# A change to a kernel

A Trainium2 kernel in raw Bass. Each change is traced through the code before it is run; then its result is given, and at the end why.

## The inputs

From the reference program:

~~~python
kernel_name = 'mk_seq_preln_d1_jaxref_r4_e4fe8c'
~~~

The reference program's inputs, by name, type and shape:

~~~text
L0_attn_src: float32 [32, 512, 256]
L0_attn_in_proj_w: float32 [768, 256]
L0_attn_in_proj_b: float32 [768]
L0_attn_out_w: float32 [256, 256]
L0_attn_out_b: float32 [256]
L0_attn_lin1_w: float32 [1024, 256]
L0_attn_lin1_b: float32 [1024]
L0_attn_lin2_w: float32 [256, 1024]
L0_attn_lin2_b: float32 [256]
L0_attn_ln1_g: float32 [256]
L0_attn_ln1_b: float32 [256]
L0_attn_ln2_g: float32 [256]
L0_attn_ln2_b: float32 [256]
L0_ffn_router_w: float32 [256, 8]
L0_ffn_w1: float32 [256, 1024]
L0_ffn_b1: float32 [1024]
L0_ffn_w2: float32 [1024, 256]
L0_ffn_b2: float32 [256]
~~~

## The kernel

This version passes the check below. Parts that the changes do not touch are left out, as marked.

~~~python
import math
from contextlib import ExitStack
import concourse.bass as bass
from concourse import mybir
F32 = mybir.dt.float32
F32R = mybir.dt.float32r
ACT = mybir.ActivationFunctionType
ALU = mybir.AluOpType
AX = mybir.AxisListType
P = 128
HL = ((0, 0), (0, 1), (1, 0))
EPS = 1e-5
# ... lines 13 to 15 left out
def build(nc, x, wqk, wv, wo, w1, w2, f1, f2, wr, bqk, bl1, bf1, rows, gb, ident_in, lomask_in, out):
    B, S, D = x.shape
    H = 16
    HD = D // H
    KT = D // P
    FT = w1.shape[2] // P
    NE = wr.shape[2]
    CH = S // P
    HALF = H // 2
    G = 16
    T = 4 * G
    ES = 8
    assert (S, D, H * CH, FT, B >= 4) == (512, 256, T, 8, True)
    ctx = ExitStack()
    with ctx:
        def sb(name, shape, dt=F32):
            return ctx.enter_context(nc.sbuf_tensor(name, shape, dt))
        def sem(name):
            return ctx.enter_context(nc.semaphore(name))
        Wqk = sb("Wqk", [P, 2, KT, 2 * D], F32R)
        Wv = sb("Wv", [P, 2, KT, D], F32R)
        Wo = sb("Wo", [P, 2, KT, D], F32R)
        W1 = sb("W1", [P, 2, KT, FT * P], F32R)
        W2 = sb("W2", [P, 2, FT, D], F32R)
        F1 = sb("F1", [P, 2, KT, FT * P], F32R)
        F2 = sb("F2", [P, 2, FT, D], F32R)
        Wr = sb("Wr", [P, 2, KT, NE], F32R)
        wr_raw = sb("wr_raw", [P, KT, NE])
# ... lines 44 to 46 left out
        rows_s = sb("rows_s", [P, D], F32R)
        ones = sb("ones", [P, P], F32R)
        lomask = sb("lomask", [P, 1])
        gains = sb("gains", [P, 4, D])
        ident = sb("ident", [P, P])
        xa = sb("xa", [P, CH, D])
        ares = sb("ares", [P, CH, D])
        y1 = sb("y1", [P, CH, D])
        x1 = sb("x1", [P, CH, D])
        aT = sb("aT", [P, 2, KT, S], F32R)
        nT = sb("nT", [P, 2, KT, S], F32R)
        rows_raw = ares[:, 0, :]
        rows_hi = nT[:, 0, 0, 0:D]
        qkhl = sb("qkhl", [P, 2, 2, S], F32R)
        qst = sb("qst", [P, H // 2, S], F32R)
        kst = sb("kst", [P, H // 2, S], F32R)
        v = sb("v", [P, CH, H, HD])
        vpad = sb("vpad", [P, 2, 4, 2 * HD])
        E = sb("E", [P, ES, S])
        praw = sb("praw", [P, S])
        g = sb("g", [P, FT, S])
        hs = sb("hs", [P, 2, 2, S], F32R)
        negmax = sb("negmax", [P, T])
        Z = sb("Z", [P, G, 4])
        rZ = sb("rZ", [P, 2, 4])
        stats = sb("stats", [P, 4, CH, 6])
        mv = sb("mv", [P, 4, CH, 2])
        veps = sb("veps", [P, 4, CH])
# ... lines 75 to 80 stand in the diff
        re = sb("re", [P, CH, NE])
        rsum = sb("rsum", [P, CH])
        rinv = sb("rinv", [P, CH])
        rp = sb("rp", [P, CH, 2])
        rps = sb("rps", [P, CH])
        rpi = sb("rpi", [P, CH])
        rq = sb("rq", [P, CH, 2])
        wsum = sb("wsum", [P, CH])
        SB = [ctx.enter_context(nc.psum_tensor(f"score{j}", [P, S], F32)) for j in range(4)]
# ... lines 90 to 95 stand in the diff
        s_carried = sem("waits_carried")
        s_w = sem("weights_loaded")
        s_scaled = sem("weights_scaled")
        s_whi = sem("weights_hi")
        s_wlo = sem("weights_lo")
        s_rows = sem("bias_rows_split")
        s_zero = sem("rows_zeroed")
        s_const = sem("constants_set")
        s_x = sem("x_loaded")
        s_x0 = sem("x_reloaded")
        s_st = [sem(f"ln{n}_stats") for n in range(4)]
        s_ag = [sem(f"ln{n}_mean_var") for n in range(4)]
        s_ve = [sem(f"ln{n}_eps_added") for n in range(4)]
        s_rs = [sem(f"ln{n}_rstd") for n in range(4)]
        s_nm = [sem(f"ln{n}_normed") for n in range(4)]
# ... lines 111 to 116 left out
        s_qklo = sem("qk_lo")
        s_scr = [sem(f"scratch_written{h}") for h in range(2)]
        s_stk = [sem(f"stacks_loaded{h}") for h in range(2)]
        s_vp = sem("v_projected")
        s_v = sem("v_ready")
        s_score = sem("scored")
        s_max = sem("max_found")
        s_exp = sem("exp_done")
        s_rz = sem("z_inverted")
        s_vpad = sem("vpad_ready")
        s_pv = sem("pv_added")
# ... lines 128 to 130 left out
        s_f2 = sem("lin2_slot_used")
        s_r2 = sem("lin2_residual_added")
# ... lines 133 to 135 left out
        s_nt = sem("nT_transposed")
        s_nthi = sem("nT_hi")
        s_ntlo = sem("nT_lo")
        s_rt = sem("router_logits")
        s_rc = sem("router_vector_steps")
        s_re = sem("router_exp")
        s_rq = sem("router_weight_steps")
        s_pc = sem("pow_constants_set")
# ... lines 144 to 150 left out
        s_pg = sem("attention_gelu")
        s_phi = sem("attention_hi")
        s_plo = sem("attention_lo")
        s_op = sem("out_projected")
# ... lines 155 to 158 left out
        s_l1 = sem("lin1_tile")
        s_l1g = sem("lin1_gelu")
        stage = [
            (x1[:].rearrange("p c d -> p (c d)"), Wqk, 2 * D * KT, wqk),
            (y1[:].rearrange("p c d -> p (c d)")[:, 0:KT * D], Wv, KT * D, wv),
            (y1[:].rearrange("p c d -> p (c d)")[:, KT * D:2 * KT * D], Wo, KT * D, wo),
            (g[:].rearrange("p c d -> p (c d)")[:, 0:2048], W1, 2048, w1),
            (g[:].rearrange("p c d -> p (c d)")[:, 2048:4096], W2, 2048, w2),
            (E[:].rearrange("p c d -> p (c d)")[:, 0:2048], F1, 2048, f1),
            (E[:].rearrange("p c d -> p (c d)")[:, 2048:4096], F2, 2048, f2),
            (wr_raw[:].rearrange("p c d -> p (c d)"), Wr, KT * NE, wr),
        ]
        NW = len(stage)
        N_LOADS = NW + 3 + 4 + 2 + 8
# ... lines 173 to 188 stand in the diff
                if rest == 0 and (gr, at) in PLACES:
                    yield PLACES[gr, at]
        def head_of(gr, j):
            half, sc, par = gr // 8, gr % 8 // 2, gr % 2
            return half, sc, par, half * HALF + 2 * j + par
        def stages(i):
            if not isinstance(i, int):
                return True, True, True
            return i + 1 < B, 0 <= i < B, i >= 1
        def has_after(i):
            return not isinstance(i, int) or i + 2 < B
        def turns(eng, body):
            body(-1)
            body(0)
# ... lines 203 to 210 left out
        def _(sp):
            for raw, _w, n, src in stage:
                sp.dma_start(raw, src.rearrange("p a b -> p (a b)")).then_inc(s_w, 16)
# ... lines 214 to 216 left out
            for n in range(4):
                sp.dma_start(gains[:, n, :], gb[n:n + 1, :].to_broadcast([P, D])).then_inc(s_w, 16)
# ... lines 219 to 225 left out
            def body(i):
                nxt, cur, prv = stages(i)
                if prv:
                    reached(sp, s_store, 32 * (i - 1))
                    sp.dma_start(x1[:], x[i - 1].rearrange("(c p) d -> p c d", p=P)).then_inc(s_x0, 16)
                if nxt:
                    for half in range(2):
                        sp.wait_ge(s_qklo, 4 * (i + 1) + 2 * half + 1)
# ... lines 234 to 238 left out
                        sp.wait_ge(s_qklo, 4 * (i + 1) + 2 * half + 2)
# ... lines 240 to 242 left out
                    for half in range(2):
                        reached(sp, s_exp, T * i + 32 * (half + 1))
# ... lines 245 to 259 left out
                if prv:
                    dst = out[i - 1].rearrange("(c p) d -> p c d", p=P)
                    for pr in range(2):
                        sp.wait_ge(s_o, 4 * (i - 1) + 2 * pr + 2)
                        sp.dma_start(dst[:, 2 * pr:2 * pr + 2, :], x1[:, 2 * pr:2 * pr + 2, :]).then_inc(s_store, 16)
# ... lines 265 to 267 left out
        def _(pe):
# ... lines 269 to 271 left out
            def bias_row(dst, n, stop=True, shared=False):
                at = slice(32 * n, 32 * n + 2)
                return pe.matmul(dst, ones[at, :], rows_s[at, :], start=False, stop=stop, skip_group_check=shared)
            def transposes(bank, src):
                for kt in range(KT):
                    for c in range(2):
                        at = (kt * 2 + c) * P
                        mm = pe.transpose(bank[:, at:at + P], src[:, c, kt * P:(kt + 1) * P], ident[:])
                return mm
            def token_major(dst, src, c, w, n_bias):
                n = 0
                for kt in range(KT):
                    for a, b in HL:
                        pe.matmul(dst, src[:, a, kt, c * P:(c + 1) * P], w[:, b, kt, :], start=(n == 0), stop=False)
                        n += 1
                return bias_row(dst, n_bias)
            def feature_major(dst, src, w, m, kts=range(KT)):
                for kt in kts:
                    for a, b in HL:
                        mm = pe.matmul(dst, w[:, b, kt, m * P:(m + 1) * P], src[:, a, kt, :],
                                       start=(kt == 0 and (a, b) == HL[0]), stop=(kt == KT - 1 and (a, b) == HL[-1]))
                return mm
            def from_slot(k, pr, w, n_bias):
                for c in range(2):
                    dst = BL[pr][:, c * D:(c + 1) * D]
                    at = slice((2 * pr + c) * P, (2 * pr + c + 1) * P)
                    for a, b in HL:
                        mm = pe.matmul(dst, hs[:, k % 2, a, at], w[:, b, k, :],
                                       start=(k == 0 and c == 0 and (a, b) == HL[0]), stop=False, skip_group_check=True)
                    if k == FT - 1:
                        mm = bias_row(dst, n_bias, stop=(c == 1), shared=True)
                return mm
            def body(i):
                nxt, cur, prv = stages(i)
                m = i - 1
                def scores(t):
# ... lines 308 to 315 left out
                    else:
                        pe.wait_ge(s_exp, T * i + t - 3)
                    at = slice(64 * par, 64 * par + 64)
                    pe.matmul(SB[j][:], kst[at, h // 2, sc * P:(sc + 1) * P], qst[at, h // 2, :],
                              start=True, stop=True).then_inc(s_score, 1)
                def add_pv(gr):
                    half, sc, par, _ = head_of(gr, 0)
                    pe.wait_ge(s_vpad, G * i + gr + 1)
                    if gr == 0:
                        reached(pe, s_pg, 2 * i)
# ... lines 326 to 328 left out
                    for j in range(4):
                        mm = pe.matmul(PV[32 * j:32 * j + 32, :], vpad[:, par, j, :], E[:, (4 * gr + j) % ES, :],
                                       start=(gr % 8 == 0), stop=(gr % 8 == 7))
                    mm.then_inc(s_pv, 1)
                def other(kind, n):
                    if kind == "F" and prv:
# ... lines 335 to 337 left out
                        if k == 0:
                            reached(pe, s_o, 4 * (m - 1) + 2 * pr + 2)
                            if pr == 1 and cur:
                                pe.wait_ge(s_v, 2 * (i + 1))
                        mm = from_slot(k, pr, W2, 2)
                        if pr == 1:
                            mm.then_inc(s_f2, 1)
                    if kind == "A" and nxt:
                        pe.wait_ge(s_nm[0], 4 * (i + 1) + 2 * n + 2)
                        if n == 0:
                            reached(pe, s_n1g, 8 * (i - 1))
                            reached(pe, s_v, 2 * (i + 1))
                        else:
                            pe.wait_ge(s_atlo, 2 * (i + 1) + n)
                        transposes(QL, xa[:, 2 * n:2 * n + 2, :]).then_inc(s_at, 1)
                    if kind == "Q" and nxt:
                        job, part = n // 2, n % 2
                        if part == 0:
                            if job == 0:
                                pe.wait_ge(s_atlo, 2 * (i + 2))
                            else:
                                pe.wait_ge(s_qklo, 4 * (i + 1) + job)
                        tile = (0, 2, 1, 3)[job]
# ... lines 361 to 389 stand in the diff
                other("F", 0)
                other("F", 1)
                other("F", 2)
                for gr in range(G + 1):
                    for j in range(4):
                        if cur and gr + 1 < G:
                            scores(4 * gr + 4 + j)
                        if j == 1 and cur and gr >= 1:
                            add_pv(gr - 1)
                        at = (0, None, 1, 2)[j]
# ... lines 400 to 409 stand in the diff
                        pe.wait_ge(s_n1g, 8 * m + k - 3)
                    feature_major(FFN1_BANKS[k % 4][:], nT, F1, k).then_inc(s_n1, 1)
                def ffn2(k):
                    pe.wait_ge(s_n2lo, 8 * m + k + 1)
                    if k == 0:
                        pe.wait_ge(s_rc, 10 * m + 1)
                        if nxt:
                            pe.wait_ge(s_v, 2 * (i + 2))
                    from_slot(k, 0, F2, 3)
                    from_slot(k, 1, F2, 3).then_inc(s_n2, 1)
                def y1_transposes(pr):
                    pe.wait_ge(s_ya[0], 2 * i + pr + 1)
                    transposes(SB[pr], y1[:, 2 * pr:2 * pr + 2, :]).then_inc(s_yt, 1)
                def lin1(k):
                    if k == 0:
                        pe.wait_ge(s_ytlo, 2 * (i + 1))
                    if k == 2 and prv:
                        pe.wait_ge(s_n1g, 8 * (m + 1))
                    if k >= 4:
# ... lines 429 to 445 stand in the diff
                        ffn1(k)
                    ffn2(FT - 3)
                    if cur:
                        y1_transposes(0)
                    ffn2(FT - 2)
                elif cur:
                    y1_transposes(0)
                if cur:
                    y1_transposes(1)
                if prv:
                    ffn2(FT - 1)
                if cur:
                    for k in range(FT):
                        lin1(k)
            turns(pe, body)
        def tT_pair(tT, part, pr):
            return tT[:, part, :, 2 * pr * P:2 * (pr + 1) * P]
        def banked(bank):
            return bank[:].rearrange("p (k t) -> p k t", k=KT)
        @block.scalar
        def _(act):
            def body(i):
                nxt, cur, prv = stages(i)
                m = i - 1
                def evacuate(kind, n):
                    if kind == "A" and nxt:
                        act.wait_ge(s_at, 2 * (i + 1) + n + 1)
                        act.activation(tT_pair(aT, 0, n), banked(QL), ACT.Copy).then_inc(s_athi, 1)
                    if kind == "Q" and nxt and n % 2 == 1:
                        job = n // 2
                        act.wait_ge(s_qk, 4 * (i + 1) + job + 1)
                        if job < 2:
                            reached(act, s_scr[1], 80 * (i + 1))
                        else:
                            act.wait_ge(s_scr[0], 80 * (i + 2))
# ... lines 481 to 489 stand in the diff
                        if t % 4 == 0:
                            reached(act, s_pv, G * i - 1 + t // 4)
                        if t == 0:
                            reached(act, s_plo, 2 * i)
                    elif t % 4 == 0:
# ... lines 495 to 501 stand in the diff
                            act.wait_ge(s_pv, G * i + 8)
                            act.activation(praw[:], PV[:], ACT.Copy).then_inc(s_praw, 1)
                    for place in place_behind(t, 0):
                        evacuate(*place)
                def keep_v(pr):
                    if nxt:
                        act.wait_ge(s_vp, 2 * (i + 1) + pr + 1)
                        if pr == 0:
                            reached(act, s_vpad, G * (i + 1))
# ... lines 511 to 529 stand in the diff
                        act.wait_ge(s_n1, 8 * m + k + 1)
                        if k == 0:
                            act.wait_ge(s_f2lo, 8 * (m + 1))
                        act.activation(g[:, k, :], FFN1_BANKS[k % 4][:], ACT.Gelu_apprx_tanh,
                                       bias=bf1_c[:, k:k + 1]).then_inc(s_n1g, 1)
                if cur:
                    y1_hi(0)
                    y1_hi(1)
                    for k in range(FT):
                        act.wait_ge(s_l1, 8 * i + k + 1)
                        if prv:
                            act.wait_ge(s_n2lo, 8 * m + k + 1)
                        act.activation(g[:, k, :], SB[k % 4][:], ACT.Gelu, bias=bl1_c[:, k:k + 1]).then_inc(s_l1g, 1)
            act.wait_ge(s_const, 1)
            turns(act, body)
        @block.vector
        def _(dve):
# ... lines 547 to 550 left out
            dve.tensor_scalar(ones[:], ident[:], 0.0, 1.0, ALU.mult, ALU.add)
            q_cols = x1[:].rearrange("p c d -> p (c d)").rearrange("p (k n) -> p k n", k=KT)[:, :, 0:D]
            dve.tensor_scalar(q_cols, q_cols, 1.0 / math.sqrt(HD), None, ALU.mult).then_inc(s_scaled, 1)
            dve.tensor_scalar(bqk_c[:, 0:2], bqk_c[:, 0:2], 1.0 / math.sqrt(HD), None, ALU.mult).then_inc(s_scaled, 1)
            dve.tensor_scalar(stage[2][0], stage[2][0], 1.0 / math.sqrt(S), None, ALU.mult).then_inc(s_scaled, 1)
# ... lines 556 to 561 left out
            for k, (raw, w, n, _src) in enumerate(stage):
                dve.wait_ge(s_whi, k + 1)
                dve.tensor_tensor(flat(w, 1), raw, flat(w, 0).bitcast(F32), ALU.subtract).then_inc(s_wlo, 1)
            dve.wait_ge(s_rows, 1)
            dve.scalar_tensor_tensor(rows_s[:], rows_hi.bitcast(F32), lomask[:], rows_raw, ALU.mult,
                                     ALU.add).then_inc(s_rows, 1)
            dve.wait_ge(s_wlo, NW)
            def ln_stats(n, src, pr, chunks=2):
                for c in range(pr * chunks, (pr + 1) * chunks):
                    dve.bn_stats(stats[:, n, c, :], src[:, c, :]).then_inc(s_st[n], 1)
            def ln_aggr(n, elem, pr, chunks=2):
                for c in range(pr * chunks, (pr + 1) * chunks):
                    dve.wait_ge(s_st[n], 4 * elem + c + 1)
                    carrier(dve)
                    dve.bn_aggr(mv[:, n, c, :], stats[:, n, c, :]).then_inc(s_ag[n], 1)
            def stats0(elem):
                dve.wait_ge(s_x, 16 * (elem + 1))
                ln_stats(0, xa, 0, CH)
                ln_aggr(0, elem, 0, CH)
            stats0(0)
            def body(i):
                nxt, cur, prv = stages(i)
                m = i - 1
                def lo_part(kind, n):
                    if kind == "A" and nxt:
                        dve.wait_ge(s_athi, 2 * (i + 1) + n + 1)
                        dve.tensor_tensor(tT_pair(aT, 1, n), banked(QL), tT_pair(aT, 0, n).bitcast(F32),
                                          ALU.subtract).then_inc(s_atlo, 1)
                    if kind == "Q" and nxt and n % 2 == 1:
                        job = n // 2
                        tile = (0, 2, 1, 3)[job]
                        dve.wait_ge(s_qkhi, 4 * (i + 1) + job + 1)
# ... lines 594 to 603 stand in the diff
                def invert_z(gr):
                    dve.wait_ge(s_exp, T * i + 4 * gr + 4)
                    dve.reciprocal(rZ[:, gr % 2, :], Z[:, gr, :]).then_inc(s_rz, 1)
                def scale_v(gr):
                    half, sc, par, h0 = head_of(gr, 0)
                    if gr >= 2:
                        dve.wait_ge(s_pv, G * i + gr - 1)
                    else:
                        reached(dve, s_pv, G * i + gr - 1)
                    dve.wait_ge(s_rz, G * i + gr + 1)
                    if gr == 0:
                        dve.wait_ge(s_v, 2 * (i + 1))
                    dve.tensor_tensor(vpad[:, par, :, par * HD:(par + 1) * HD], v[:, sc, h0:h0 + 7:2, :],
                                      rZ[:, gr % 2, :].unsqueeze(2).to_broadcast([P, 4, HD]),
                                      ALU.mult).then_inc(s_vpad, 1)
                def add_lin2(pr):
# ... lines 620 to 631 stand in the diff
                    if prv and t in LN_AT:
                        step, n, pr = LN_AT[t]
                        if step == "add":
                            add_lin2(pr)
                        if step == "stats":
                            if n == 2:
                                dve.wait_ge(s_r2, 2 * m + pr + 1)
                            else:
                                dve.wait_ge(s_x1, 2 * m + pr + 1)
# ... lines 641 to 647 stand in the diff
                    dve.wait_ge(s_rc, 10 * m + 1)
                    carrier(dve)
                    for c in range(CH):
                        dve.max(rs[:, c, :], rl[:, c, :]).then_inc(s_rc, 1)
                    dve.wait_ge(s_rc, 10 * m + 5)
                    dve.tensor_tensor(rd[:], rs[:], rs[:, :, 0:1].to_broadcast([P, CH, NE]),
                                      ALU.subtract).then_inc(s_rc, 1)
                def router_weights():
                    dve.wait_ge(s_re, m + 1)
                    dve.reduce_sum(rsum[:], re[:], AX.X).then_inc(s_rc, 1)
                    dve.wait_ge(s_rc, 10 * m + 7)
                    dve.reciprocal(rinv[:], rsum[:]).then_inc(s_rc, 1)
                    dve.wait_ge(s_rc, 10 * m + 8)
                    dve.tensor_tensor(rp[:], re[:, :, 0:2], rinv[:].unsqueeze(2).to_broadcast([P, CH, 2]),
                                      ALU.mult).then_inc(s_rc, 1)
                    dve.wait_ge(s_rc, 10 * m + 9)
                    dve.reduce_sum(rps[:], rp[:], AX.X).then_inc(s_rc, 1)
                    dve.wait_ge(s_rc, 10 * m + 10)
                    dve.reciprocal(rpi[:], rps[:]).then_inc(s_rq, 1)
                    dve.wait_ge(s_rq, 3 * m + 1)
                    dve.tensor_tensor(rq[:], rp[:], rpi[:].unsqueeze(2).to_broadcast([P, CH, 2]),
                                      ALU.mult).then_inc(s_rq, 1)
                    dve.wait_ge(s_rq, 3 * m + 2)
                    dve.reduce_sum(wsum[:], rq[:], AX.X).then_inc(s_rq, 1)
                def ffn2_split(k):
# ... lines 673 to 678 stand in the diff
                    dve.wait_ge(s_n2hi, 8 * m + k + 1)
# ... lines 680 to 693 stand in the diff
                    if prv:
                        dve.wait_ge(s_nt, 2 * m + pr + 1)
                    at = slice(2 * pr, 2 * pr + 2)
                    dve.tensor_tensor(y1[:, at, :], SB[pr][:].rearrange("p (c d) -> p c d", c=2), ares[:, at, :],
                                      ALU.add).then_inc(s_r1, 1)
                    dve.wait_ge(s_r1, 2 * i + pr + 1)
                    ln_stats(1, y1, pr)
                    ln_aggr(1, i, pr)
                def y1_lo(pr):
                    dve.wait_ge(s_ythi, 2 * i + pr + 1)
                    dve.tensor_tensor(tT_pair(aT, 1, pr), banked(SB[pr]), tT_pair(aT, 0, pr).bitcast(F32),
                                      ALU.subtract).then_inc(s_ytlo, 1)
                def output(pr):
                    dve.wait_ge(s_n2, 8 * (m + 1))
                    for c in range(2 * pr, 2 * pr + 2):
                        dve.scalar_tensor_tensor(x1[:, c, :], BL[pr][:, (c % 2) * D:(c % 2 + 1) * D], wsum[:, c:c + 1],
                                                 x1[:, c, :], ALU.mult, ALU.add).then_inc(s_o, 1)
# ... lines 711 to 732 stand in the diff
            turns(dve, body)
# ... lines 734 to 740 stand in the diff
            pool.memset(veps[:], 1.0).then_inc(s_const, 1)
            pool.wait_ge(s_const, 1)
            def ln_rstd(n, elem, pr, chunks=2):
                at = slice(pr * chunks, (pr + 1) * chunks)
                pool.wait_ge(s_ag[n], 4 * elem + (pr + 1) * chunks)
                carrier(pool)
                units = CH // chunks
                pool.tensor_scalar(veps[:, n, at], mv[:, n, at, 1], EPS, None, ALU.add).then_inc(s_ve[n], 1)
                pool.tensor_scalar(negmean[:, n, at], mv[:, n, at, 0], -1.0, None, ALU.mult).then_inc(s_ve[n], 1)
                pool.wait_ge(s_ve[n], 2 * units * elem + 2 * pr + 2)
                for q in range(0, chunks, 2):
                    c = pr * chunks + q
                    pool.tensor_tensor(rstd[:, n, c:c + 2], veps[:, n, c:c + 2], half_c[:], ALU.pow).then_inc(s_rs[n], 1)
                pool.wait_ge(s_rs[n], 2 * elem + (pr + 1) * chunks // 2)
                carrier(pool)
            def norm(n, dst, src, c):
                pool.tensor_scalar(dst, src, negmean[:, n, c:c + 1], rstd[:, n, c:c + 1], ALU.add,
                                   ALU.mult).then_inc(s_nm[n], 1)
            def ln0(elem):
                ln_rstd(0, elem, 0, CH)
                for c in range(CH):
                    norm(0, xa[:, c, :], xa[:, c, :], c)
            ln0(0)
            def body(i):
                nxt, cur, prv = stages(i)
                m = i - 1
                def affine1(pr):
                    at = y1[:, 2 * pr:2 * pr + 2, :]
                    pool.wait_ge(s_nm[1], 4 * i + 2 * pr + 2)
                    gain = gains[:, 0:1, :].to_broadcast([P, 2, D])
                    shift = gains[:, 1:2, :].to_broadcast([P, 2, D])
                    pool.tensor_tensor(at, at, gain, ALU.mult).then_inc(s_ga[0], 1)
                    pool.wait_ge(s_ga[0], 2 * i + pr + 1)
                    pool.tensor_tensor(at, at, shift, ALU.add).then_inc(s_ya[0], 1)
                def lin2_split(k):
                    pool.wait_ge(s_l1g, 8 * m + k + 1)
                    if k >= 2:
# ... lines 778 to 783 stand in the diff
                    pool.tensor_tensor(hs[:, k % 2, 1, :], g[:, k, :], hs[:, k % 2, 0, :].bitcast(F32),
                                       ALU.subtract).then_inc(s_f2lo, 1)
                def ln1(pr):
                    ln_rstd(1, i, pr)
                    for c in range(2 * pr, 2 * pr + 2):
                        norm(1, y1[:, c, :], y1[:, c, :], c)
                    affine1(pr)
                def ln2(pr):
                    ln_rstd(2, m, pr)
                    for c in range(2 * pr, 2 * pr + 2):
                        norm(2, y1[:, c, :], y1[:, c, :], c)
                    at = slice(2 * pr, 2 * pr + 2)
                    pool.wait_ge(s_nm[2], 4 * m + 2 * pr + 2)
                    pool.tensor_tensor(y1[:, at, :], y1[:, at, :], gains[:, 2:3, :].to_broadcast([P, 2, D]),
# ... lines 798 to 800 left out
                    pool.tensor_tensor(x1[:, at, :], x1[:, at, :], y1[:, at, :], ALU.add).then_inc(s_x1, 1)
                def shift_x1(pr):
# ... lines 803 to 805 left out
                    pool.tensor_tensor(at, at, gains[:, 3:4, :].to_broadcast([P, 2, D]), ALU.add).then_inc(s_ya[1], 1)
                def ln3(pr):
                    ln_rstd(3, m, pr)
                    for c in range(2 * pr, 2 * pr + 2):
                        norm(3, y1[:, c, :], x1[:, c, :], c)
                if prv:
                    for k in range(FT):
                        lin2_split(k)
                    shift_x1(0)
                    shift_x1(1)
                    ln2(0)
                    ln2(1)
                    ln3(0)
                    ln3(1)
                if cur:
                    ln1(0)
                if nxt:
                    pool.wait_ge(s_nm[0], 4 * (i + 2))
                    reached(pool, s_r1, 2 * (i + 1))
                    carrier(pool)
# ... lines 826 to 831 stand in the diff
def kernel(L0_attn_src, L0_attn_in_proj_w, L0_attn_in_proj_b, L0_attn_out_w, L0_attn_out_b, L0_attn_lin1_w,
           L0_attn_lin1_b, L0_attn_lin2_w, L0_attn_lin2_b, L0_attn_ln1_g, L0_attn_ln1_b, L0_attn_ln2_g,
           L0_attn_ln2_b, L0_ffn_router_w, L0_ffn_w1, L0_ffn_b1, L0_ffn_w2, L0_ffn_b2):
    import numpy as np
    import concourse.bacc as bacc
    from concourse.bass_utils import run_bass_kernel_spmd
    def arr(a):
        return np.asarray(a)
    def tiles(w):
        k, n = w.shape
        return np.ascontiguousarray(w.reshape(k // P, P, n).transpose(1, 0, 2))
    def cols(b):
        return np.ascontiguousarray(b.reshape(-1, P).T)
# ... lines 845 to 849 left out
    arrays = {
        "x": np.ascontiguousarray(x),
        "wqk": tiles(w_in[:2 * d].T), "wv": tiles(w_in[2 * d:].T), "wo": tiles(arr(L0_attn_out_w).T),
        "w1": tiles(arr(L0_attn_lin1_w).T), "w2": tiles(arr(L0_attn_lin2_w).T),
# ... lines 854 to 860 left out
    aps = [nc.dram_tensor(f"in_{n}", a.shape, mybir.dt.from_np(a.dtype), kind="ExternalInput").ap()
           for n, a in arrays.items()]
    out = nc.dram_tensor("out", x.shape, F32, kind="ExternalOutput").ap()
# ... lines 864 to 866 left out
~~~

## The check

Each version is built for the chip and then run in the instruction-level simulator with its race detector on. The run must end, and the outputs must be finite and agree with the reference within bounds. A version can fail by a data race, a semaphore race, a deadlock, NaN or inf, wrong values, a read of memory that it has not written, or a refusal by the build. The simulator fills memory that was never written with NaN and refuses most reads of bytes that still belong to an earlier tile.

## Change 1, to the kernel above

~~~diff
--- before.py
+++ after.py
@@ -75,6 +75,7 @@
         negmean = sb("negmean", [P, 4, CH])
         rstd = sb("rstd", [P, 4, CH])
         half_c = sb("half_c", [P, 2])
+        e_c = sb("e_c", [P, CH, NE])
         rl = sb("rl", [P, CH, NE])
         rs = sb("rs", [P, CH, NE])
         rd = sb("rd", [P, CH, NE])
@@ -90,6 +91,7 @@
         PV = ctx.enter_context(nc.psum_tensor("pv", [P, S], F32))
         QL = ctx.enter_context(nc.psum_tensor("ql", [P, S], F32))
         BL = [ctx.enter_context(nc.psum_tensor(f"bl{j}", [P, S], F32)) for j in range(2)]
+        hs_parts = hs[:].rearrange("p k a t -> p a k t")
         FFN1_BANKS = (QL, SB[2], SB[3], PV)
         q_scr = nc.dram_tensor("q_scratch", [2, HALF, 2 * HD, S], F32, kind="Internal").ap()
         k_scr = nc.dram_tensor("k_scratch", [2, HALF, 3 * HD, S], F32, kind="Internal").ap()
@@ -173,16 +175,14 @@
         def carrier(eng):
             eng.sem_inc(s_carried, 1)
         PLACES = {(gr, at): w for gr, at, *w in (
-            (0, 2, "F", 3), (1, 0, "F", 4), (1, 1, "A", 0), (1, 2, "F", 5),
-            (2, 0, "F", 6), (2, 2, "F", 7), (3, 0, "F", 8), (3, 1, "A", 1), (3, 2, "F", 9),
-            (4, 0, "F", 10), (4, 2, "F", 11), (5, 0, "F", 12), (5, 2, "F", 13), (6, 0, "F", 14), (6, 2, "F", 15),
-            (7, 0, "Q", 0), (7, 2, "Q", 1), (8, 2, "Q", 2), (9, 0, "Q", 3), (10, 0, "Q", 4), (10, 2, "Q", 5),
-            (11, 2, "Q", 6), (12, 0, "Q", 7), (13, 0, "N", 0), (14, 0, "N", 1), (14, 1, "V", 0), (14, 2, "V", 1),
-            (15, 0, "R", 0), (15, 1, "R", 1), (15, 2, "R", 2), (16, 0, "R", 3), (16, 1, "V", 2), (16, 2, "V", 3))}
-        LN_AT = {33: ("add", 2, 0), 34: ("stats", 2, 0), 35: ("aggr", 2, 0),
-                 38: ("add", 2, 1), 39: ("stats", 2, 1), 40: ("aggr", 2, 1),
-                 44: ("stats", 3, 0), 45: ("aggr", 3, 0), 50: ("stats", 3, 1), 51: ("aggr", 3, 1)}
-        TAIL = 8
+            (0, 0, "A", 0), (0, 2, "F", 3), (1, 0, "F", 4), (1, 2, "A", 1), (2, 0, "F", 5), (2, 2, "F", 6),
+            (3, 0, "Q", 0), (3, 2, "Q", 1), (4, 0, "F", 7), (4, 2, "F", 8), (5, 0, "Q", 2), (5, 2, "Q", 3),
+            (6, 0, "F", 9), (6, 2, "F", 10), (7, 0, "F", 11), (7, 2, "F", 12), (8, 0, "Q", 4), (8, 2, "Q", 5),
+            (9, 0, "F", 13), (9, 2, "F", 14), (10, 0, "F", 15), (10, 2, "Q", 6), (11, 0, "Q", 7))}
+        LN_AT = {46: ("add", 2, 0), 47: ("stats", 2, 0), 48: ("aggr", 2, 0),
+                 50: ("add", 2, 1), 51: ("stats", 2, 1), 52: ("aggr", 2, 1),
+                 56: ("stats", 3, 0), 57: ("aggr", 3, 0), 64: ("stats", 3, 1), 65: ("aggr", 3, 1)}
+        TAIL = 2
         def place_behind(t, lag):
             for at in range(3):
                 gr, rest = divmod(t - lag - (2, 4, 5)[at], 4)
@@ -361,29 +361,28 @@
                         mm = feature_major(QL[:], aT, Wqk, tile, (part,))
                         if part == 1:
                             mm.then_inc(s_qk, 1)
-                    if kind == "N" and prv:
-                        pe.wait_ge(s_nm[3], 4 * m + 2 * n + 2)
-                        pe.wait_ge(s_r2, 2 * m + n + 1)
-                        transposes(BL[n], y1[:, 2 * n:2 * n + 2, :]).then_inc(s_nt, 1)
-                    if kind == "V" and nxt:
-                        bank = (QL, BL[1])[n // 2]
-                        if n == 0:
-                            pe.wait_ge(s_qklo, 4 * (i + 2))
-                        if n == 2 and prv:
-                            pe.wait_ge(s_ntlo, 2 * (m + 1))
-                        mm = token_major(bank[:, n % 2 * D:(n % 2 + 1) * D], aT, n, Wv, 0)
-                        if n % 2 == 1:
-                            mm.then_inc(s_vp, 1)
-                    if kind == "R" and prv:
-                        if n == 0:
-                            pe.wait_ge(s_ntlo, 2 * (m + 1))
-                        dst = BL[0][:, 2 * n * NE:2 * (n + 1) * NE].rearrange("p (r e) -> p r e", r=2)
+                def value(c):
+                    if c == 0:
+                        pe.wait_ge(s_qklo, 4 * (i + 2))
+                    if c == 2 and prv:
+                        pe.wait_ge(s_r2, 2 * (m + 1))
+                    mm = token_major((QL, BL[1])[c // 2][:, c % 2 * D:(c % 2 + 1) * D], aT, c, Wv, 0)
+                    if c % 2 == 1:
+                        mm.then_inc(s_vp, 1)
+                def ln3_transposes(n):
+                    pe.wait_ge(s_nm[3], 4 * m + 2 * n + 2)
+                    if cur:
+                        pe.wait_ge(s_exp, T * i + T - 1 + n)
+                    transposes(SB[2 + n], y1[:, 2 * n:2 * n + 2, :]).then_inc(s_nt, 1)
+                def router():
+                    pe.wait_ge(s_r2, 2 * (m + 1))
+                    for c in range(CH):
+                        dst = BL[0][:, 2 * c * NE:2 * (c + 1) * NE].rearrange("p (r e) -> p r e", r=2)
                         for kt in range(KT):
                             for a in range(2):
-                                mm = pe.matmul(dst, nT[:, a, kt, n * P:(n + 1) * P], Wr[:, :, kt, :],
+                                mm = pe.matmul(dst, nT[:, a, kt, c * P:(c + 1) * P], Wr[:, :, kt, :],
                                                start=(kt == 0 and a == 0), stop=(kt == 1 and a == 1))
-                        if n == CH - 1:
-                            mm.then_inc(s_rt, 1)
+                    mm.then_inc(s_rt, 1)
                 if cur:
                     for t in range(4):
                         scores(t)
@@ -400,10 +399,10 @@
                         if (gr, at) in PLACES:
                             other(*PLACES[gr, at])
                 def ffn1(k):
-                    if k == 0 and nxt:
-                        pe.wait_ge(s_v, 2 * (i + 1) + 1)
-                    if k == 1 and cur:
-                        pe.wait_ge(s_exp, T * (i + 1))
+                    if k == 0:
+                        pe.wait_ge(s_ntlo, 2 * (m + 1))
+                        if nxt:
+                            pe.wait_ge(s_v, 2 * (i + 1) + 1)
                     if k == 3 and cur:
                         pe.wait_ge(s_pg, 2 * (i + 1))
                     if k >= 4:
@@ -429,17 +428,24 @@
                         pe.wait_ge(s_l1g, 8 * i + k - 3)
                     feature_major(SB[k % 4][:], aT, W1, k).then_inc(s_l1, 1)
                 if prv:
-                    ffn1(0)
-                    ffn1(1)
+                    ln3_transposes(0)
+                for c in range(CH):
+                    if nxt:
+                        value(c)
+                    if c == 2 and prv:
+                        ln3_transposes(1)
                 if cur:
                     for pr in range(2):
                         for c in range(2):
                             if pr == 0 and c == 0:
                                 pe.wait_ge(s_exp, T * (i + 1))
                                 pe.wait_ge(s_plo, 2 * (i + 1))
-                            mm = token_major(SB[pr][:, c * D:(c + 1) * D], aT, 2 * pr + c, Wo, 1)
+                            mm = token_major(SB[pr][:, c * D:(c + 1) * D], hs_parts, 2 * pr + c, Wo, 1)
                         mm.then_inc(s_op, 1)
                 if prv:
+                    ffn1(0)
+                    ffn1(1)
+                    router()
                     ffn1(2)
                     for k in range(3, FT):
                         ffn2(k - 3)
@@ -481,9 +487,6 @@
                         tile = (0, 2, 1, 3)[job]
                         act.activation(qkhl[:, job % 2, 0, :], QL[:], ACT.Identity,
                                        bias=bqk_c[:, tile:tile + 1]).then_inc(s_qkhi, 1)
-                    if kind == "N" and prv:
-                        act.wait_ge(s_nt, 2 * m + n + 1)
-                        act.activation(tT_pair(nT, 0, n), banked(BL[n]), ACT.Copy).then_inc(s_nthi, 1)
                 def exp(t):
                     act.wait_ge(s_max, T * i + t + 1)
                     if t < ES:
@@ -495,7 +498,7 @@
                         act.wait_ge(s_pv, G * i + t // 4 - 1)
                     act.activation(E[:, t % ES, :], SB[t % 4][:], ACT.Exp, bias=negmax[:, t:t + 1],
                                    accum_out=Z[:, t // 4, t % 4:t % 4 + 1]).then_inc(s_exp, 1)
-                for t in range(T + TAIL):
+                for t in range(T):
                     if cur and t < T:
                         exp(t)
                         if t == 35:
@@ -511,19 +514,22 @@
                         act.activation(v[:, 2 * pr:2 * pr + 2, :, :].rearrange("p c h d -> p (c h d)"),
                                        (QL, BL[1])[pr][:],
                                        ACT.Copy).then_inc(s_v, 1)
+                def ln3_hi(n):
+                    if prv:
+                        act.wait_ge(s_nt, 2 * m + n + 1)
+                        act.activation(tT_pair(nT, 0, n), banked(SB[2 + n]), ACT.Copy).then_inc(s_nthi, 1)
+                if cur:
+                    act.activation(E[:, 0, :], praw[:], ACT.Gelu).then_inc(s_pg, 1)
+                    act.wait_ge(s_pv, G * (i + 1))
+                    act.activation(E[:, 1, :], PV[:], ACT.Gelu).then_inc(s_pg, 1)
+                ln3_hi(0)
                 keep_v(0)
-                if prv:
-                    act.wait_ge(s_rc, 10 * m + 6)
-                    act.activation(re[:], rd[:], ACT.Exp).then_inc(s_re, 1)
-                if cur:
-                    act.wait_ge(s_pv, G * (i + 1))
-                    act.activation(E[:, 0, :], praw[:], ACT.Gelu).then_inc(s_pg, 1)
-                    act.activation(E[:, 1, :], PV[:], ACT.Gelu).then_inc(s_pg, 1)
+                ln3_hi(1)
                 keep_v(1)
                 def y1_hi(pr):
                     act.wait_ge(s_yt, 2 * i + pr + 1)
-                    if pr == 0:
-                        act.wait_ge(s_op, 2 * (i + 1))
+                    if pr == 0 and nxt:
+                        act.wait_ge(s_vp, 2 * (i + 2))
                     act.activation(tT_pair(aT, 0, pr), banked(SB[pr]), ACT.Copy).then_inc(s_ythi, 1)
                 if prv:
                     for k in range(FT):
@@ -594,10 +600,6 @@
                         dve.scalar_tensor_tensor(qkhl[:, job % 2, 1, :], QL[:], bqk_c[:, tile:tile + 1],
                                                  qkhl[:, job % 2, 0, :].bitcast(F32), ALU.add,
                                                  ALU.subtract).then_inc(s_qklo, 1)
-                    if kind == "N" and prv:
-                        dve.wait_ge(s_nthi, 2 * m + n + 1)
-                        dve.tensor_tensor(tT_pair(nT, 1, n), banked(BL[n]), tT_pair(nT, 0, n).bitcast(F32),
-                                          ALU.subtract).then_inc(s_ntlo, 1)
                 def find_max(t):
                     dve.wait_ge(s_score, T * i + t + 1)
                     dve.tensor_reduce(negmax[:, t:t + 1], SB[t % 4][:], AX.X, ALU.max, negate=True).then_inc(s_max, 1)
@@ -620,12 +622,12 @@
                     dve.wait_ge(s_f2, 8 * (m + 1))
                     at = y1[:, 2 * pr:2 * pr + 2, :]
                     dve.tensor_tensor(at, BL[pr][:].rearrange("p (c d) -> p c d", c=2), at, ALU.add).then_inc(s_r2, 1)
-                for t in range(T + TAIL + 4):
-                    if cur and t % 4 == 3 and 7 <= t < T + 4:
+                for t in range(T + TAIL):
+                    if cur and t % 4 == 3 and t >= 7:
                         invert_z(t // 4 - 1)
                     if cur and t < T:
                         find_max(t)
-                    if cur and t % 4 == 3 and 7 <= t < T + 4:
+                    if cur and t % 4 == 3 and t >= 7:
                         scale_v(t // 4 - 1)
                     for place in place_behind(t, 4):
                         lo_part(*place)
@@ -641,7 +643,14 @@
                             ln_stats(n, (y1, x1)[n - 2], pr)
                         if step == "aggr":
                             ln_aggr(n, m, pr)
-                if prv:
+                if cur:
+                    invert_z(G - 1)
+                    scale_v(G - 1)
+                def ln3_lo(n):
+                    dve.wait_ge(s_nthi, 2 * m + n + 1)
+                    dve.tensor_tensor(tT_pair(nT, 1, n), banked(SB[2 + n]), tT_pair(nT, 0, n).bitcast(F32),
+                                      ALU.subtract).then_inc(s_ntlo, 1)
+                def router_sort():
                     dve.wait_ge(s_rt, m + 1)
                     halves = BL[0][:, 0:2 * CH * NE].rearrange("p (c r e) -> p c r e", c=CH, r=2)
                     dve.tensor_reduce(rl[:], halves.rearrange("p c r e -> p c e r"), AX.X, ALU.add).then_inc(s_rc, 1)
@@ -673,6 +682,8 @@
                     dve.wait_ge(s_n1g, 8 * m + k + 1)
                     if k < 2:
                         dve.wait_ge(s_f2, 8 * m + 7 + k)
+                        if cur:
+                            dve.wait_ge(s_op, 2 * (i + 1))
                     else:
                         dve.wait_ge(s_n2, 8 * m + k - 1)
                     dve.tensor_copy(hs[:, k % 2, 0, :], g[:, k, :]).then_inc(s_n2hi, 1)
@@ -680,14 +691,13 @@
                     dve.tensor_tensor(hs[:, k % 2, 1, :], g[:, k, :], hs[:, k % 2, 0, :].bitcast(F32),
                                       ALU.subtract).then_inc(s_n2lo, 1)
                 def attention_split():
-                    if nxt:
-                        dve.wait_ge(s_vp, 2 * (i + 2))
+                    if prv:
+                        dve.wait_ge(s_f2, 8 * (m + 1))
                     for n in range(2):
                         dve.wait_ge(s_pg, 2 * i + n + 1)
-                        dve.tensor_copy(aT[:, 0, n, :], E[:, n, :]).then_inc(s_phi, 1)
-                    for n in range(2):
+                        dve.tensor_copy(hs[:, n, 0, :], E[:, n, :]).then_inc(s_phi, 1)
                         dve.wait_ge(s_phi, 2 * i + n + 1)
-                        dve.tensor_tensor(aT[:, 1, n, :], E[:, n, :], aT[:, 0, n, :].bitcast(F32),
+                        dve.tensor_tensor(hs[:, n, 1, :], E[:, n, :], hs[:, n, 0, :].bitcast(F32),
                                           ALU.subtract).then_inc(s_plo, 1)
                 def add_attention(pr):
                     dve.wait_ge(s_op, 2 * i + pr + 1)
@@ -711,22 +721,24 @@
                 if cur:
                     attention_split()
                 if prv:
+                    ln3_lo(0)
+                    ln3_lo(1)
+                for n in range(2):
+                    if cur:
+                        add_attention(n)
+                if prv:
                     ffn2_split(0)
                     ffn2_split(1)
-                if cur:
-                    add_attention(0)
-                    add_attention(1)
-                if prv:
+                    router_sort()
                     for k in range(2, FT):
                         ffn2_split(k)
-                        if k == 2:
-                            router_weights()
                 if cur:
                     y1_lo(0)
                     y1_lo(1)
                 if has_after(i):
                     stats0(i + 2)
                 if prv:
+                    router_weights()
                     dve.wait_ge(s_rq, 3 * (m + 1))
                     output(0)
                     output(1)
@@ -734,7 +746,8 @@
         @block.gpsimd
         def _(pool):
             pool.memset(half_c[:], -0.5).then_inc(s_pc, 1)
-            pool.wait_ge(s_pc, 1)
+            pool.memset(e_c[:], math.e).then_inc(s_pc, 1)
+            pool.wait_ge(s_pc, 2)
             pool.wait_ge(s_wlo, NW)
             pool.wait_ge(s_w, 16 * N_LOADS)
             pool.wait_ge(s_rows, 2)
@@ -778,6 +791,7 @@
                         pool.wait_ge(s_f2, 8 * m + k - 1)
                     else:
                         reached(pool, s_n2, 8 * (m - 1) + 7 + k)
+                        pool.wait_ge(s_op, 2 * (m + 1))
                     carrier(pool)
                     pool.tensor_scalar(hs[:, k % 2, 0, :], g[:, k, :], 1.0, 0.0, ALU.mult, ALU.add).then_inc(s_f2hi, 1)
                     pool.wait_ge(s_f2hi, 8 * m + k + 1)
@@ -826,6 +840,9 @@
                     pool.tensor_scalar(ares[:], xa[:], 1.0, 0.0, ALU.mult, ALU.add).then_inc(s_acopy, 1)
                 if cur:
                     ln1(1)
+                if prv:
+                    pool.wait_ge(s_rc, 10 * m + 6)
+                    pool.tensor_tensor(re[:], e_c[:], rd[:], ALU.pow).then_inc(s_re, 1)
                 if has_after(i):
                     ln0(i + 2)
             turns(pool, body)
~~~

### Trace

1. Hunks in order.
 - A new SBUF tile `e_c` [P, CH, NE].
 - A view `hs_parts` of `hs`, with part and slot exchanged.
 - `PLACES`, `LN_AT` and `TAIL` are rewritten; kinds N, V and R leave the table.
 - PE: `value`, `ln3_transposes` and `router` move behind the score loop. The LN3 transposes go to SB[2], SB[3] instead of BL. The out-projection reads `hs_parts` instead of `aT`. The waits of `ffn1(0)`/`ffn1(1)` change.
 - Scalar: kind N becomes `ln3_hi`, the loop shrinks to T, and the router Exp goes. The Gelu of `praw` into E[:, 0] now stands before the wait on `s_pv`. `y1_hi` waits on `s_vp`.
 - Vector: kind N becomes `ln3_lo`, the last `invert_z`/`scale_v` follow the loop, and `attention_split` writes `hs`. The router's sort part becomes `router_sort`, `router_weights` is called later, and `s_op` waits are added.
 - Pool: memset of `e_c`, `s_pc` to 2, an `s_op` wait, and the router exponential as `pow`.

2. Does the new table keep order and counts? F runs 3 to 15 in rising (gr, at), after F0 to F2 up front. A0, A1 and Q0 to Q7 are also rising. On Scalar a place runs at t = 4gr + (2, 4, 5)[at]: A0 at 2, A1 at 9, Q1 at 17, Q7 at 46, all below 64. On Vector it is 4 later, so the last is 50, below T + TAIL = 66. The last `LN_AT` entry is 65, the last trip.

3. Can the A/Q chain stall? A1 on PE stands behind scores(11) and needs `s_atlo` from Vector t = 6; score 6 is already out. Q0 at gr 3 needs A1's low part at t = 13, with scores up to 16 out. Job 0 evacuates after exp(17) and its low part runs at t = 21; Q2 at gr 5 follows scores(24). Job 2 evacuates at t = 37 after `s_scr[0]`, for which SP needs only jobs 0 and 1. No cycle in these.

4. Is lin2 finished before `add_lin2` blocks Vector at t = 46? F15 sits at gr 10, j = 0, behind scores(44). Its slots come from Pool's `lin2_split`, which now also waits `s_op` 2(m+1), an increment of the preceding body. Vector at 46 therefore gets 8(m+1) without needing itself. Stats of LN3 at 56 and 64 need `s_x1`, for which Pool needs aggregates from t = 48 and 52. Both lie earlier.

5. Are SB[2], SB[3] free for the LN3 transposes? `pe.wait_ge(s_exp, T * i + T - 1 + n)`: n = 0 gives 63 exps, covering t = 62 in SB[2]; n = 1 gives 64, covering t = 63 in SB[3]. Each exp itself waited for its maximum. `ffn1(1)` overwrites SB[2] after `ffn1(0)` waited `s_ntlo` 2(m+1), which closes the readers.

6. Values: QL is released by `s_qklo` 4(i+2). BL[1] is released by `s_r2` 2(m+1), where `add_lin2` was the last reader. `ffn1(0)` takes QL after `s_v` 2(i+1)+1, that is after `keep_v(0)`. `ffn2(0)` takes BL after `s_rc` 10m+1 and `s_v` 2(i+2).

7. Scalar's Gelu block, in its new order:
`act.activation(E[:, 0, :], praw[:], ACT.Gelu).then_inc(s_pg, 1)`
`act.wait_ge(s_pv, G * (i + 1))`
`act.activation(E[:, 1, :], PV[:], ACT.Gelu)`.
Who last reads E[:, 0]? Slots are `t % ES` with ES = 8. Group 14 has t = 56 to 59, slots 0 to 3; group 15 has slots 4 to 7. So `add_pv(14)` with j = 0 reads `E[:, 56 % 8, :]` = E[:, 0, :]. Is its completion seen by Scalar before the first Gelu?

8. The waits Scalar has passed by then: in `exp`, `act.wait_ge(s_pv, G * i + t // 4 - 1)` only when t % 4 == 0. At t = 60 this is 16i + 14, meaning `add_pv(0)` to `add_pv(13)`. `add_pv(14)` raises the count to 16i + 15, and no printed wait between exp(60) and the Gelu asks for it. The last evacuation is at t = 46 and the `praw` copy at 35 asks only for 16i + 8.

9. Could it be ordered by way of `s_max`? exp(63) waits 64i + 64, raised by `find_max(63)`. On Vector at t = 63 the order is `invert_z(14)`, `find_max(63)`, `scale_v(14)`. `add_pv(14)` waits `s_vpad` 16i + 15, which `scale_v(14)` raises after `find_max(63)`. By PE's order, scores(63) is issued at gr = 14, j = 3, and `add_pv(14)` at gr = 15, j = 1, behind it. So everything Scalar waits for lies ahead of `add_pv(14)`, and nothing after it returns to Scalar. The first Gelu write and the matmul's read of E[:, 0] are unordered.

10. What the removed order did: before, `act.wait_ge(s_pv, G * (i + 1))` stood ahead of both Gelus, so all sixteen groups had been read. Now only the second Gelu has it. Body 0 is the first with `cur`, so the conflict occurs from the first element. The engines are synchronised only through semaphores, by the architecture page of the Trainium skill, so no queue order joins PE's read to Scalar's write. Depending on timing, group 14 may also multiply by Gelu output, a wrong value that follows from the same fault.

11. Remaining places. `attention_split` into `hs` waits `s_f2` 8(m+1) when prv, after lin2's last slot read. `ffn2_split(0)` and `(1)` wait `s_op` 2(i+1), so the out-projection has read `hs`. `lin2_split` k < 2 waits the same for the next turn. `y1_hi(0)` overwrites `aT` after `s_vp` 2(i+2), covering the value matmuls.

12. Router: `e_c` is set and `s_pc` waited to 2 before use. Pool's `pow` waits `s_rc` 10m + 6, which is 1 reduction, 4 maxima and 1 subtraction. Vector's `router_sort` precedes that without needing `s_re`, and `router_weights` comes after `y1_lo`, so Pool's earlier `ln1(1)` is not blocked by it. `rd` and `re` are SBUF, legal for Pool.

13. Tail deadlock check: Pool's ln3 precedes ln1(0), and PE's LN3 transposes precede the out-projection. `add_attention` waits `s_nt` before overwriting y1. No cycle is seen.

14. Weighing: the only fault found is the WAR on E[:, 0] between Scalar's early Gelu and PE's `add_pv(14)`. It is unordered on every schedule and present from body 0. Wrong values would be a consequence, with the race detector meeting it first. The forecast is a data race.

Verdict before the run: it fails with a data race (chance of passing: 4 in 100).

### Result

The version failed with a data race.

~~~text
RaceCondition: Single-core race (core 0)
READ(E) without proper synchronization with prior op WRITE(E) which is Activation instruction #80, but this READ is only synchronized with Activation instructions through #75.
Prior Instruction I-4196 : ACT Activation out=[dt.float32@E_set:[[4096, 128], [1, 512]]] in=[dt.float32@praw_set:[[512, 128], [1, 512]], 0, 1, 0] func=ActivationFunctionType.Gelu  update:S[attention_gelu]++1
Current Instruction I-677 :  PE Matmult wait:S[vpad_ready]>=15 out=[dt.float32@pv_set:[[512, 32], [1, 512]]] in=[dt.float32@E_set:[[4096, 128], [1, 512]], dt.float32@vpad_set:[[256, 128], [1, 32]]] start_tensor_calc=False stop_tensor_calc=False tile_size=(128, 32) tile_position=(0, 0) 
~~~

## Why change 1 failed

Another version passed the same check. Against the failing version:

~~~diff
--- before.py
+++ after.py
@@ -519,9 +519,9 @@
                         act.wait_ge(s_nt, 2 * m + n + 1)
                         act.activation(tT_pair(nT, 0, n), banked(SB[2 + n]), ACT.Copy).then_inc(s_nthi, 1)
                 if cur:
-                    act.activation(E[:, 0, :], praw[:], ACT.Gelu).then_inc(s_pg, 1)
+                    act.activation(praw[:], praw[:], ACT.Gelu).then_inc(s_pg, 1)
                     act.wait_ge(s_pv, G * (i + 1))
-                    act.activation(E[:, 1, :], PV[:], ACT.Gelu).then_inc(s_pg, 1)
+                    act.activation(E[:, 0, :], PV[:], ACT.Gelu).then_inc(s_pg, 1)
                 ln3_hi(0)
                 keep_v(0)
                 ln3_hi(1)
@@ -695,9 +695,10 @@
                         dve.wait_ge(s_f2, 8 * (m + 1))
                     for n in range(2):
                         dve.wait_ge(s_pg, 2 * i + n + 1)
-                        dve.tensor_copy(hs[:, n, 0, :], E[:, n, :]).then_inc(s_phi, 1)
+                        src = (praw[:], E[:, 0, :])[n]
+                        dve.tensor_copy(hs[:, n, 0, :], src).then_inc(s_phi, 1)
                         dve.wait_ge(s_phi, 2 * i + n + 1)
-                        dve.tensor_tensor(hs[:, n, 1, :], E[:, n, :], hs[:, n, 0, :].bitcast(F32),
+                        dve.tensor_tensor(hs[:, n, 1, :], src, hs[:, n, 0, :].bitcast(F32),
                                           ALU.subtract).then_inc(s_plo, 1)
                 def add_attention(pr):
                     dve.wait_ge(s_op, 2 * i + pr + 1)
~~~

`act.activation(E[:, 0, :], praw[:], ACT.Gelu)` writes E slot 0 ahead of `act.wait_ge(s_pv, G * (i + 1))`. With ES = 8, group 14 uses t = 56 to 59, so `add_pv(14)` at j = 0 reads `E[:, 56 % 8, :]`, the same bytes. The message names that pair: I-677 waits `vpad_ready` >= 15, which is gr = 14 in body 0, and I-4196 is the Gelu of `praw`.

Scalar's last wait on `s_pv` before the Gelu is at exp(60), for 14 groups. Its later waits on `s_max` reach `find_max(63)`, which Vector issues before the `scale_v(14)` that releases I-677. PE in turn knows Scalar only through exp(59), likely the message's #75. Neither side waits for the other. In the kernel before the change, `act.wait_ge(s_pv, G * (i + 1))` preceded both Gelus.

The repair is a cure. The first Gelu works in place in `praw`, the PV Gelu takes E[:, 0] after the wait for all 16 groups, and `attention_split` reads those two places. The next `praw` copy, at t = 35, is behind the wait on `s_plo` at t = 0.

The deciding rule, that engines meet only through semaphores, is the Trainium skill's architecture page. A chip could multiply group 14 by Gelu output, so it is exposed too.

The trace in hindsight. Steps 7 to 9 decided it: slot 56 % 8 = 0, the last `s_pv` wait at 16i + 14, and `find_max(63)` ahead of `scale_v(14)`. The message confirms the pair and the body, since `vpad_ready` >= 15 is gr = 14 with i = 0.



Step 3's claim about what SP needs rests partly on left-out lines of SP's body. The trace named no second fault; the later pass bears out, for the simulator, the closures in steps 2 to 6 and 11 to 13, whose lines the repair leaves alone apart from the sources of `attention_split`. How often a chip would read the Gelu output was not run.

To carry over. When a write into a ring slot is moved ahead of a semaphore wait, find the slot's last reader by its index modulo the ring size and check that an earlier wait on the writing engine already counts that reader's completion.
